# A change to a kernel

A Trainium2 kernel in raw Bass. Each change is traced through the code before it is run; then its result is given, and at the end why.

## The inputs

From the reference program:

~~~python
kernel_name = 'mk_decoder_postln_d1_seqx_r4_eae3f8'
~~~

The reference program's inputs, by name, type and shape:

~~~text
x: float32 [64, 128, 256]
ctx_768: float32 [64, 128, 192]
L0_attn_time_decay: float32 [256]
L0_attn_time_first: float32 [256]
L0_attn_Wk: float32 [256, 256]
L0_attn_Wv: float32 [256, 256]
L0_attn_Wr: float32 [256, 256]
L0_attn_Wo: float32 [256, 256]
L0_attn_ln_gamma: float32 [256]
L0_attn_ln_beta: float32 [256]
L0_xattn_Wq: float32 [256, 512]
L0_xattn_Wk: float32 [192, 512]
L0_xattn_Wv: float32 [192, 512]
L0_xattn_Wout: float32 [512, 256]
L0_xattn_bout: float32 [256]
L0_ffn_group_centroids: float32 [8, 256]
L0_ffn_expert_centroids: float32 [32, 256]
L0_ffn_bias: float32 [32]
L0_ffn_wg: float32 [32, 256, 512]
L0_ffn_wu: float32 [32, 256, 512]
L0_ffn_wd: float32 [32, 512, 256]
L0_ffn_sg: float32 [256, 512]
L0_ffn_su: float32 [256, 512]
L0_ffn_sd: float32 [512, 256]
~~~

## The kernel

This version passes the check below. Parts that the changes do not touch are left out, as marked.

~~~python
from contextlib import ExitStack
# ... lines 2 to 7 stand in the diff
ACT = mybir.ActivationFunctionType
AX = mybir.AxisListType
P = 128
B, T, D = 64, 128, 256
TG = 4
NG = B // TG
GW = TG * T
GX = TG * D
DC = D // P
# ... lines 17 to 20 left out
HID = 512
HC = HID // P
E, G, K = 32, 8, 4
# ... lines 24 to 31 stand in the diff
NEG = 1e9
def rows(x, g, j=0, n=TG):
    return x[:, bass.ds(g * GX + j * D, n * D)]
# ... lines 35 to 38 left out
ONE = 1
DMA = 16
def begin(eng, *counts, dma=()):
    for c in counts:
        eng.sem_inc(c, ONE)
    for c in dma:
        eng.sem_inc(c, DMA)
class Parts:
    def __init__(self, nc, ctx, tag):
        self.nc, self.ctx, self.tag = nc, ctx, tag
    def sb(self, name, shape, dt=F32):
        return self.ctx.enter_context(self.nc.sbuf_tensor(self.tag + name, shape, dt))
    def bank(self, name):
        return self.ctx.enter_context(self.nc.psum_tensor(self.tag + name, [P, 512], F32))
    def sem(self, name):
        return self.ctx.enter_context(self.nc.semaphore(self.tag + name))
# ... lines 55 to 58 left out
        zero, ones = p.sb("zero", [P, T]), p.sb("ones", [P, T])
# ... lines 60 to 64 left out
        fill, ident, sig, tri = p.sem("fill"), p.sem("ident"), p.sem("sig"), p.sem("tri")
# ... lines 66 to 69 left out
            def _(sp):
                with nc.allow_non_contiguous_dma(reason="short vectors"):
                    for dst, src in ((td, dram["td"]), (tf, dram["tf"]), (k.gam, dram["gam"]), (k.bet, dram["bet"])):
                        sp.dma_start(dst[:], src.rearrange("(c p) -> p c", p=P)).then_inc(vec_in, 16)
                sp.dma_start(cen[0:G, :], dram["gcen"]).then_inc(cen_in, 16)
                sp.dma_start(cen[G:G + E, :], dram["ecen"]).then_inc(cen_in, 16)
                sp.dma_start(k.ebias[:], dram["ebias"].rearrange("(a e) -> a e", a=1).to_broadcast([P, E])).then_inc(vec_in, 16)
                sp.dma_start(k.bout[:], dram["bout"].rearrange("(a e) -> a e", a=1).to_broadcast([P, D])).then_inc(vec_in, 16)
                sp.wait_ge(vec_in, 96)
# ... lines 79 to 99 left out
            def _(act):
                act.wait_ge(vec_in, 96)
                act.activation(k.td[:], td[:], ACT.Sigmoid).then_inc(sig, 1)
                act.activation(k.tf[:], tf[:], ACT.Sigmoid).then_inc(sig, 1)
# ... lines 104 to 130 left out
            def _(pe):
                pe.wait_ge(ident, 1)
                pe.wait_ge(cent, 4)
                for c in range(DC):
                    last = pe.transpose(tp[:, c * (G + E):(c + 1) * (G + E)], cen[:, c * P:(c + 1) * P],
                                        k.ident[0:G + E, 0:G + E])
                last.then_inc(cen_t, 1)
# ... lines 138 to 149 left out
        bank_t, bank_o = p.bank("t"), p.bank("o")
        bank = [{n: p.bank(f"{n}{c}") for n in "kvr"} for c in range(DC)]
        w_in, x_in = p.sem("w_in"), p.sem("x_in")
        stat_rdy, mv_rdy, ve_rdy, rs_rdy = p.sem("stat"), p.sem("mv"), p.sem("ve"), p.sem("rs")
        xn_rdy, t_done, xnt_rdy = p.sem("xn"), p.sem("t_done"), p.sem("xnt")
        kvr_done, kv_rdy, sr_rdy = p.sem("kvr"), p.sem("kv"), p.sem("sr")
        w_rdy, run_rdy, wkv_rdy, y_rdy = p.sem("w"), p.sem("run"), p.sem("wkv"), p.sem("y")
        o_done, h_rdy, stat2_rdy, mv2_rdy = p.sem("o_done"), p.sem("h"), p.sem("stat2"), p.sem("mv2")
# ... lines 158 to 172 left out
                def turn(g, c):
                    if c == 0:
                        pe.wait_ge(xn_rdy, ONE + g + 1)
                    pe.wait_ge(xnt_rdy, ONE + DC * g + c)
                    for j in range(TG):
                        last = pe.transpose(bank_t[:, j * P:(j + 1) * P], xn[:, j, c * P:(c + 1) * P], k.ident[:])
                    last.then_inc(t_done, 1)
# ... lines 180 to 222 left out
                def gate(g):
                    for c in range(DC):
                        act.wait_ge(kvr_done, ONE + 3 * DC * g + 3 * c + 1)
                        act.wait_ge(kv_rdy, ONE + DC * g + c)
                        act.activation(kc[:, c, :], bank[c]["k"][:], ACT.Copy).then_inc(kc_rdy, 1)
                        act.wait_ge(kvr_done, ONE + 3 * DC * g + 3 * c + 3)
                        act.wait_ge(y_rdy, ONE + DC * g)
                        act.activation(sr[:, c, :], bank[c]["r"][:], ACT.Sigmoid).then_inc(sr_rdy, 1)
# ... lines 231 to 331 left out
def attention_stage(nc, k, dram):
    with ExitStack() as ctx:
# ... lines 334 to 336 left out
        xs, xt = p.sb("xs", [P, TG, D]), p.sb("xt", [P, DC, GW])
# ... lines 338 to 342 left out
        ot = p.sb("ot", [P, IC, T])
        top, nbias = p.sb("top", [P, HEADS]), p.sb("nbias", [P, HEADS])
        den, rden = p.sb("den", [P, HEADS]), p.sb("rden", [P, HEADS])
        stat, mv = p.sb("stat", [P, TG, 6]), p.sb("mv", [P, TG, 2])
        ve, rs = p.sb("ve", [P, TG]), p.sb("rs", [P, TG])
        bank_a = [p.bank(f"a{i}") for i in range(2)]
        bank_s = [p.bank(f"s{i}") for i in range(2)]
        bank_t = [p.bank(f"t{i}") for i in range(2)]
        bank_v, bank_o = p.bank("v"), p.bank("o")
        w_in, wo_in = p.sem("w_in"), p.sem("wo_in")
        c_in = [p.sem(f"c_in{i}") for i in range(2)]
        a_done, a_out = p.sem("a_done"), p.sem("a_out")
        s_done, top_rdy, nb_rdy, e_rdy = p.sem("s_done"), p.sem("top"), p.sem("nb"), p.sem("e")
        rden_rdy, n_rdy, t_done, t_out = p.sem("rden"), p.sem("n"), p.sem("t_done"), p.sem("t_out")
        v_done, ot_rdy, o_done, h_rdy = p.sem("v_done"), p.sem("ot"), p.sem("o_done"), p.sem("h")
        xb_rdy, stat_rdy, mv_rdy, ve_rdy = p.sem("xb"), p.sem("stat"), p.sem("mv"), p.sem("ve")
        rs_rdy, x2_rdy, x2_out, xs_rdy = p.sem("rs"), p.sem("x2"), p.sem("x2_out"), p.sem("xs")
# ... lines 360 to 366 left out
        def groups(eng, slot, part):
# ... lines 368 to 371 left out
            with eng.Fori(0, (NG - 2) // 2) as i:
                for par in (1, 0):
                    g = 2 * i + (1 if par else 2)
                    for b in range(TG):
                        slot(g, par, b, lambda g=g, par=par, b=b: part(g + 1, 1 - par, b), False)
            for b in range(TG):
                slot(NG - 1, 1, b, lambda: None, False)
        with nc.Block() as block:
            @block.sync
            def _(sp):
                begin(sp, dma=(w_in, wo_in, *c_in, x2_out,))
                sp.dma_start(wq[:], dram["wq"].rearrange("(c p) n -> p c n", p=P)).then_inc(w_in, 16)
                sp.dma_start(wk[:], dram["wxk"].rearrange("(c p) n -> p c n", p=CC)).then_inc(w_in, 16)
                sp.dma_start(ct[0][:], ctx_d[:, :, 0:GW]).then_inc(c_in[0], 16)
                sp.dma_start(wv[:], dram["wxv"].rearrange("(c p) n -> p c n", p=CC)).then_inc(w_in, 16)
                sp.dma_start(wo[:], dram["wout"].rearrange("(c p) n -> p c n", p=P)).then_inc(wo_in, 16)
                sp.dma_start(ct[1][:], ctx_d[:, :, GW:2 * GW]).then_inc(c_in[1], 16)
                def store(g):
                    sp.wait_ge(x2_rdy, ONE + g + 1)
                    sp.dma_start(k.x2_d[bass.ds(g * GW, GW), :].rearrange("(b t) d -> t b d", b=TG),
                                 grouped(rows(k.x, g))).then_inc(x2_out, 16)
                with sp.Fori(0, (NG - 2) // 2) as i:
                    for par in range(2):
                        g = 2 * i + par
                        sp.wait_ge(a_done, ONE + NJ * (g + 1))
                        sp.dma_start(ct[par][:], ctx_d[:, :, bass.ds((g + 2) * GW, GW)]).then_inc(c_in[par], 16)
                        store(g)
                store(NG - 2)
                store(NG - 1)
                sp.wait_ge(x2_out, DMA + 16 * NG)
            @block.tensor
            def _(pe):
                begin(pe, a_done, s_done, t_done, v_done, o_done)
                def part(g, par, q):
                    for n in PARTS[q]:
# ... lines 407 to 471 left out
            def _(act):
                begin(act, e_rdy, t_out)
                def slot(g, par, b, fill, first):
# ... lines 475 to 485 left out
                    for r in range(2):
                        act.wait_ge(t_done, ONE + 2 * s + r + 1)
                        act.activation(prob_t[:, r * IC:(r + 1) * IC, :],
                                       bank_t[r][:].rearrange("p (m t) -> p m t", m=IC), ACT.Copy).then_inc(t_out, 1)
                groups(act, slot, lambda g, par, q: None)
            @block.gpsimd
            def _(pool):
                begin(pool, xs_rdy, xb_rdy, ve_rdy, rs_rdy)
                def stage(g):
                    pool.tensor_copy(xs[:], grouped(rows(k.x, g))).then_inc(xs_rdy, 1)
                    pool.tensor_tensor(grouped(rows(k.x, g)), grouped(rows(k.x, g)),
                                       k.bout[:, None, :].to_broadcast([P, TG, D]), ALU.add).then_inc(xb_rdy, 1)
# ... lines 498 to 571 left out
def router_stage(nc, k, dram):
    with ExitStack() as ctx:
        p = Parts(nc, ctx, "r_")
        xs, xt = p.sb("xs", [P, TG, D]), p.sb("xt", [P, DC, GW])
# ... lines 576 to 582 left out
        etop, eidx, esel = p.sb("etop", [P, TG, 8]), p.sb("eidx", [P, TG, 8], U32), p.sb("esel", [P, TG, K])
        dif, ex = p.sb("dif", [P, TG, K]), p.sb("ex", [P, TG, K])
        esum, er = p.sb("esum", [P, TG]), p.sb("er", [P, TG])
        hot, hit = p.sb("hot", [P, TG, K, E]), p.sb("hit", [P, TG, K, E])
        mask, sofar = p.sb("mask", [P, TG, E]), p.sb("sofar", [P, TG, E])
# ... lines 588 to 594 stand in the diff
        ssq_rdy, nrm_rdy, ex_rdy = p.sem("ssq"), p.sem("nrm"), p.sem("ex")
        step, mask_rdy, pos_rdy, slot_rdy = p.sem("step"), p.sem("mask"), p.sem("pos"), p.sem("slot")
        xs_rdy, posc_rdy, hand_rdy = p.sem("xs"), p.sem("posc"), p.sem("hand")
        scattered, dif_rdy, tok_rdy = p.sem("scattered"), p.sem("dif"), p.sem("tok")
        blank_rdy, blanked, half_rdy = p.sem("blank_rdy"), p.sem("blanked"), p.sem("half")
        STEPS = 29
        with nc.Block() as block:
            @block.sync
# ... lines 603 to 609 stand in the diff
                begin(pe, t_done, sc_done, p_done)
                with pe.Fori(0, NG) as g:
                    for c in range(DC):
                        pe.wait_ge(xs_rdy, ONE + g + 1)
                        pe.wait_ge(xt_rdy, ONE + DC * g)
# ... lines 615 to 675 left out
            def _(dve):
                begin(dve, step, mask_rdy, pos_rdy, slot_rdy, posc_rdy, dif_rdy)
                with dve.Fori(0, NG) as g:
                    done = [0]
                    def then(ins):
                        done[0] += 1
                        ins.then_inc(step, 1)
                        dve.wait_ge(step, ONE + STEPS * g + done[0])
# ... lines 684 to 731 left out
                    then(dve.tensor_copy(sofar[:, 0, :], k.count[:]))
                    for j in range(1, TG):
# ... lines 734 to 740 stand in the diff
                    then(dve.tensor_tensor(dif[:], ex[:], er[:, :, None].to_broadcast([P, TG, K]), ALU.mult))
                    dve.wait_ge(p_done, ONE + g + 1)
# ... lines 743 to 754 left out
                    dve.tensor_tensor(slot_i[:], far[:], base[:], ALU.add).then_inc(slot_rdy, 1)
                    dve.tensor_scalar(posc[:], pos[:], float(CAP - 1), None, ALU.min).then_inc(posc_rdy, 1)
                    dve.wait_ge(posc_rdy, ONE + g + 1)
# ... lines 758 to 938 stand in the diff
        wg, wu, wd = p.sb("wg", [P, DC, HID]), p.sb("wu", [P, DC, HID]), p.sb("wd", [P, HC, D])
        idx = [p.sb(f"idx{i}", [P, TG, K], I32) for i in range(2)]
        row = [p.sb(f"row{i}", [P, TG, K, D]) for i in range(2)]
        res = [p.sb(f"res{i}", [P, TG, D]) for i in range(2)]
        xs, xt = p.sb("xs", [P, TG, D]), p.sb("xt", [P, DC, GW])
        sg, ht = [p.sb(f"sg{i}", [P, GW]) for i in range(2)], p.sb("ht", [P, HC, GW])
        stat, mv = p.sb("stat", [P, TG, 6]), p.sb("mv", [P, TG, 2])
        ve, rs = p.sb("ve", [P, TG]), p.sb("rs", [P, TG])
        bank_t = [p.bank(f"t{i}") for i in range(2)]
        bank_g = [p.bank(f"g{i}") for i in range(2)]
        bank_u = [p.bank(f"u{i}") for i in range(2)]
        bank_d = [p.bank(f"d{i}") for i in range(2)]
        w_in, xs_rdy, idx_rdy = p.sem("w_in"), p.sem("xs"), p.sem("idx")
        row_in = [p.sem(f"row_in{i}") for i in range(2)]
        t_done, xt_rdy, g_done, u_done = p.sem("t_done"), p.sem("xt"), p.sem("g_done"), p.sem("u_done")
        sg_rdy, h_rdy, d_done, sum_rdy = p.sem("sg"), p.sem("h"), p.sem("d_done"), p.sem("sum")
        add_rdy, stat_rdy, mv_rdy, ve_rdy = p.sem("add"), p.sem("stat"), p.sem("mv"), p.sem("ve")
        rs_rdy, res_rdy = p.sem("rs"), p.sem("res")
        stored = [p.sem(f"stored{i}") for i in range(2)]
        out_d = dram["out"].rearrange("b t d -> t b d")
        with nc.Block() as block:
# ... lines 960 to 973 left out
            def _(pool):
                begin(pool, xs_rdy, idx_rdy, ve_rdy, rs_rdy)
                def fetch(g, i, a, first=False):
# ... lines 977 to 980 left out
                    pool.tensor_copy(idx[a][:].rearrange("p t q -> p (t q)"),
                                     k.slot[:, bass.ds(g * TG * K, TG * K)]).then_inc(idx_rdy, 1)
                    pool.wait_ge(idx_rdy, ONE + g + 1)
                    apart(pool, k.past_pool)
                    for j in range(TG):
                        for q in range(K):
                            pool.indirect_dma_start(row[a][:, j, q, :], None, k.out_d,
                                                    bass.IndirectOffsetOnAxis(ap=idx[a][:, j, q:q + 1], axis=0))\
                                .then_inc(row_in[a], 16)
                def rstd(g):
                    pool.wait_ge(mv_rdy, ONE + g + 1)
                    apart(pool, k.past_pool)
                    pool.tensor_scalar(ve[:], mv[:, :, 1], EPS, None, ALU.add).then_inc(ve_rdy, 1)
# ... lines 994 to 1005 left out
            def _(pe):
                begin(pe, t_done, g_done, u_done, d_done)
                def turn(g):
                    pe.wait_ge(xs_rdy, ONE + g + 1)
                    pe.wait_ge(xt_rdy, ONE + DC * g)
                    for c in range(DC):
                        for j in range(TG):
                            last = pe.transpose(bank_t[c][:, j * P:(j + 1) * P], xs[:, j, c * P:(c + 1) * P], k.ident[:])
                        last.then_inc(t_done, 1)
# ... lines 1015 to 1043 left out
            def _(act):
                begin(act, xt_rdy, sg_rdy)
                act.sem_inc(sg_rdy, 1)
                def turned(g):
                    act.wait_ge(u_done, ONE + HC * g)
                    for c in range(DC):
                        act.wait_ge(t_done, ONE + DC * g + c + 1)
                        act.activation(xt[:, c, :], bank_t[c][:], ACT.Copy).then_inc(xt_rdy, 1)
                def gate(g):
                    for m in range(HC):
                        act.wait_ge(g_done, ONE + HC * g + m + 1)
                        act.wait_ge(h_rdy, ONE + HC * g + m)
                        act.activation(sg[m % 2][:], bank_g[m % 2][:], ACT.Silu).then_inc(sg_rdy, 1)
                turned(0)
                with act.Fori(0, NG - 1) as g:
                    gate(g)
                    turned(g + 1)
                gate(NG - 1)
# ... lines 1062 to 1105 left out
def build(nc, dram):
    with ExitStack() as ctx:
        def sb(name, shape, dt=F32):
            return ctx.enter_context(nc.sbuf_tensor(name, shape, dt))
        k = Kept()
        k.x = sb("x", [P, B * D])
        k.ident, k.before, k.ones = sb("ident", [P, P]), sb("before", [P, P]), sb("ones", [P, P])
# ... lines 1113 to 1116 left out
        k.bout, k.ebias = sb("bout", [P, D]), sb("ebias", [P, E])
        k.cent, k.iota_e = sb("cent", [P, DC, G + E]), sb("iota_e", [P, E])
        k.tok, k.count = sb("tok", [P, TG], I32), sb("count", [P, E])
# ... lines 1120 to 1131 stand in the diff
    "x": "x", "td": "L0_attn_time_decay", "tf": "L0_attn_time_first", "gam": "L0_attn_ln_gamma",
    "bet": "L0_attn_ln_beta", "wq": "L0_xattn_Wq", "wxk": "L0_xattn_Wk", "wxv": "L0_xattn_Wv",
    "wout": "L0_xattn_Wout", "bout": "L0_xattn_bout", "gcen": "L0_ffn_group_centroids",
# ... lines 1135 to 1138 left out
def kernel(**inputs):
# ... lines 1140 to 1147 left out
    dram = {n: nc.dram_tensor(f"in_{n}", a.shape, mybir.dt.from_np(a.dtype), kind="ExternalInput").ap()
            for n, a in arrays.items()}
    dram["out"] = nc.dram_tensor("out_rows", (B, T, D), F32, kind="ExternalOutput").ap()
# ... lines 1151 to 1153 left out
~~~

## The check

Each version is built for the chip and then run in the instruction-level simulator with its race detector on. The run must end, and the outputs must be finite and agree with the reference within bounds. A version can fail by a data race, a semaphore race, a deadlock, NaN or inf, wrong values, a read of memory that it has not written, or a refusal by the build. The simulator fills memory that was never written with NaN and refuses most reads of bytes that still belong to an earlier tile.

## Change 1, to the kernel above

~~~diff
--- before.py
+++ after.py
@@ -2,6 +2,7 @@
 import concourse.bass as bass
 from concourse import mybir
 F32 = mybir.dt.float32
+F32R = mybir.dt.float32r
 I32 = mybir.dt.int32
 U32 = mybir.dt.uint32
 ALU = mybir.AluOpType
@@ -24,8 +25,11 @@
 EG = E // G
 NTOP = G // 2
 CAP = int(B * T / E * K * 1.25)
-ST = CAP // P
-SLOTS = E * CAP
+TI, RT = 4, 112
+SETW = TI * RT
+NSET = -(-CAP // SETW)
+ES = NSET * SETW
+SLOTS = E * ES
 FAR = 4 * SLOTS
 EPS = 1e-5
 SCALE = DH ** -0.5
@@ -588,7 +592,7 @@
         pos, kept, posc = p.sb("pos", [P, TG, K]), p.sb("kept", [P, TG, K]), p.sb("posc", [P, TG, K])
         base = p.sb("base", [P, TG, K])
         far, slot_i = p.sb("far", [P, TG, K]), p.sb("slot_i", [P, TG, K], I32)
-        blank = p.sb("blank", [P, SLOTS // P], I32)
+        blank = p.sb("blank", [RT, (SLOTS + SETW) // RT], I32)
         bank_t = [p.bank(f"t{i}") for i in range(2)]
         bank_s, bank_p = p.bank("s"), p.bank("p")
         t_done, xt_rdy, sc_done, p_done = p.sem("t_done"), p.sem("xt"), p.sem("sc_done"), p.sem("p_done")
@@ -603,7 +607,7 @@
             def _(sp):
                 begin(sp, dma=(blanked,))
                 sp.wait_ge(blank_rdy, ONE + 1)
-                sp.dma_start(k.slot_tok.rearrange("(p n) a -> p (n a)", p=P), blank[:]).then_inc(blanked, 16)
+                sp.dma_start(k.slot_tok.rearrange("(p n) a -> p (n a)", p=RT), blank[:]).then_inc(blanked, 16)
                 sp.wait_ge(blanked, DMA + 16)
             @block.tensor
             def _(pe):
@@ -734,7 +738,7 @@
                         then(dve.tensor_tensor(sofar[:, j, :], sofar[:, j - 1, :], mask[:, j - 1, :], ALU.add))
                     dve.tensor_tensor(k.count[:], sofar[:, TG - 1, :], mask[:, TG - 1, :], ALU.add)\
                        .then_inc(mask_rdy, 1)
-                    then(dve.tensor_scalar(base[:], esel[:], float(CAP), None, ALU.mult))
+                    then(dve.tensor_scalar(base[:], esel[:], float(ES), None, ALU.mult))
                     dve.wait_ge(ex_rdy, ONE + g + 1)
                     then(dve.tensor_reduce(esum[:], ex[:], AX.X, ALU.add))
                     then(dve.reciprocal(er[:], esum[:]))
@@ -758,181 +762,345 @@
                     dve.tensor_tensor(k.slot[:, bass.ds(g * TG * K, TG * K)].rearrange("p (t q) -> p t q", t=TG),
                                       posc[:], base[:], ALU.add).then_inc(hand_rdy, 1)
                     assert done[0] == STEPS, done[0]
+def plan_stage(nc, k):
+    with ExitStack() as ctx:
+        p = Parts(nc, ctx, "p_")
+        taken, n_items, more = p.sb("taken", [P, E]), p.sb("n_items", [P, E]), p.sb("more", [P, E])
+        ones, upto, whole = p.sb("ones", [P, E]), p.sb("upto", [P, E]), p.sb("whole", [P, E])
+        item, col, col_i = p.sb("item", [P, 1]), p.sb("col", [P, 4]), p.sb("col_i", [P, 4], I32)
+        bank = p.bank("n")
+        item_rdy, tot, step, listed, plan_in = (p.sem(n) for n in ("item", "tot", "step", "listed", "plan_in"))
+        with nc.Block() as block:
+            @block.tensor
+            def _(pe):
+                pe.matmul(bank[:, 0:E], k.ones[:], k.count[:], start=True, stop=True).then_inc(tot, 1)
+            @block.gpsimd
+            def _(pool):
+                pool.iota(item[:], pattern=[[0, 1]], base=0, channel_multiplier=1,
+                          allow_small_or_imprecise_dtypes=True).then_inc(item_rdy, 1)
+            @block.vector
+            def _(dve):
+                done = [0]
+                def then(ins):
+                    done[0] += 1
+                    ins.then_inc(step, 1)
+                    dve.wait_ge(step, done[0])
+                dve.wait_ge(tot, 1)
+                then(dve.tensor_scalar(taken[:], bank[:, 0:E], float(CAP), None, ALU.min))
+                then(dve.tensor_scalar(n_items[:], taken[:], 0.0, None, ALU.is_gt))
+                for s in range(1, NSET):
+                    then(dve.tensor_scalar(more[:], taken[:], float(s * SETW), None, ALU.is_gt))
+                    then(dve.tensor_tensor(n_items[:], n_items[:], more[:], ALU.add))
+                then(dve.memset(ones[:], 1.0))
+                then(dve.tensor_tensor_scan(upto[:], ones[:], n_items[:], 0.0, ALU.mult, ALU.add))
+                dve.wait_ge(item_rdy, 1)
+                then(dve.tensor_scalar(whole[:], upto[:], item[:, 0:1], None, ALU.is_le))
+                then(dve.tensor_reduce(col[:, 0:1], whole[:], AX.X, ALU.add))
+                then(dve.tensor_tensor(more[:], n_items[:], whole[:], ALU.mult))
+                then(dve.tensor_reduce(col[:, 1:2], more[:], AX.X, ALU.add))
+                then(dve.tensor_tensor(col[:, 2:3], item[:], col[:, 1:2], ALU.subtract))
+                then(dve.tensor_scalar(col[:, 2:3], col[:, 2:3], float(SETW), None, ALU.mult))
+                then(dve.tensor_scalar(col[:, 3:4], col[:, 0:1], float(ES), None, ALU.mult))
+                then(dve.tensor_tensor(col[:, 3:4], col[:, 3:4], col[:, 2:3], ALU.add))
+                then(dve.tensor_scalar(col_i[:, 0:1], col[:, 3:4], float(SLOTS), None, ALU.min))
+                then(dve.tensor_scalar(col_i[:, 1:2], col[:, 0:1], float(E - 1), None, ALU.min))
+                then(dve.tensor_copy(col_i[:, 2:3], upto[:, E - 1:E]))
+                dve.tensor_copy(col_i[:, 3:4], upto[:, E - 1:E]).then_inc(listed, 1)
+            @block.sync
+            def _(sp):
+                sp.wait_ge(listed, 1)
+                sp.dma_start(k.plan_d, col_i[:]).then_inc(plan_in, 16)
+                sp.wait_ge(plan_in, 16)
+                sp.dma_start(k.plan[:], k.plan_d.rearrange("w f -> (w f)").rearrange("(a n) -> a n", a=1))\
+                    .then_inc(plan_in, 16)
+                sp.wait_ge(plan_in, 32)
+def split_product(pe, out, chunks):
+    last = None
+    for n, ((lh, ll), (rh, rl)) in enumerate(chunks):
+        for t, (a, b) in enumerate(((lh, rh), (lh, rl), (ll, rh))):
+            last = pe.matmul(out, a, b, start=(n == 0 and t == 0), stop=(n == len(chunks) - 1 and t == 2))
+    return last
 def expert_stage(nc, k, dram):
     with ExitStack() as ctx:
         p = Parts(nc, ctx, "e_")
-        wg = [p.sb(f"wg{i}", [P, DC, HID]) for i in range(2)]
-        wu = [p.sb(f"wu{i}", [P, DC, HID]) for i in range(2)]
-        wd = [p.sb(f"wd{i}", [P, HC, D]) for i in range(2)]
-        tok = [p.sb(f"tok{i}", [P, ST], I32) for i in range(2)]
-        xg = [p.sb(f"xg{i}", [P, ST, D]) for i in range(2)]
-        xt = p.sb("xt", [P, DC, 512])
-        sg = [p.sb(f"sg{i}", [P, 512]) for i in range(2)]
-        ht = [p.sb(f"ht{i}", [P, HC, 512]) for i in range(2)]
-        out = [p.sb(f"out{i}", [P, ST, D]) for i in range(2)]
+        raw_g, raw_u, raw_d = p.sb("raw_g", [P, DC, HID]), p.sb("raw_u", [P, DC, HID]), p.sb("raw_d", [P, HC, D])
+        wg = [[p.sb(f"wg{i}{h}", [P, DC, HID], F32R) for h in "hl"] for i in range(2)]
+        wu = [[p.sb(f"wu{i}{h}", [P, DC, HID], F32R) for h in "hl"] for i in range(2)]
+        wd = [[p.sb(f"wd{i}{h}", [P, HC, D], F32R) for h in "hl"] for i in range(2)]
+        tok = [p.sb(f"tok{i}", [RT, TI], I32) for i in range(2)]
+        xg = [p.sb(f"xg{i}", [RT, TI, D]) for i in range(2)]
+        xt = [p.sb(f"xt{h}", [P, DC, SETW], F32R) for h in "hl"]
+        sg = [p.sb(f"sg{i}", [P, SETW]) for i in range(2)]
+        hid = [p.sb(f"hid{i}", [P, SETW]) for i in range(2)]
+        ht = [[p.sb(f"ht{i}{h}", [P, HC, SETW], F32R) for h in "hl"] for i in range(2)]
+        out = [p.sb(f"out{i}", [RT, TI, D]) for i in range(2)]
         bank_t = [p.bank(f"t{i}") for i in range(2)]
         bank_g = [p.bank(f"g{i}") for i in range(2)]
         bank_u = [p.bank(f"u{i}") for i in range(2)]
         bank_d = [p.bank(f"d{i}") for i in range(2)]
-        w_in = [p.sem(f"w_in{i}") for i in range(2)]
+        g_in, u_in, d_in = p.sem("g_in"), p.sem("u_in"), p.sem("d_in")
         tok_in = [p.sem(f"tok_in{i}") for i in range(2)]
         x_in = [p.sem(f"x_in{i}") for i in range(2)]
-        t_done, xt_rdy, g_done, u_done = p.sem("t_done"), p.sem("xt"), p.sem("g_done"), p.sem("u_done")
-        sg_rdy, h_rdy, d_done, out_rdy = p.sem("sg"), p.sem("h"), p.sem("d_done"), p.sem("out")
         stored = [p.sem(f"stored{i}") for i in range(2)]
-        SETS = [(0, 4), (4, 4), (8, 2)]
-        NS = len(SETS)
-        PAIRS = ST // 2
-        NE2 = E // 2
+        t_done, xh_rdy, xl_rdy = p.sem("t_done"), p.sem("xh"), p.sem("xl")
+        g_done, u_done, d_done = p.sem("g_done"), p.sem("u_done"), p.sem("d_done")
+        sg_rdy, hid_rdy, hh_rdy, hl_rdy = p.sem("sg"), p.sem("hid"), p.sem("hh"), p.sem("hl")
+        wh_rdy, wl_rdy, out_rdy = p.sem("wh"), p.sem("wl"), p.sem("out")
+        dh_rdy, dl_rdy = p.sem("dh"), p.sem("dl")
+        ROUNDS = E * NSET // 2
+        NP = TI // 2
         gate_d = dram["eg"].rearrange("e (c p) n -> p e c n", p=P)
         up_d = dram["eu"].rearrange("e (c p) n -> p e c n", p=P)
         down_d = dram["ed"].rearrange("e (c p) n -> p e c n", p=P)
-        tok_d = k.slot_tok.rearrange("(e p n) a -> p e (n a)", e=E, p=P)
-        out_d = k.out_d.rearrange("(e p n) d -> p e (n d)", e=E, p=P)
-        WS = 3
-        down_before = [sum(n // 2 for _, n in SETS[:s]) for s in range(NS + 1)]
-        def sets(i):
-            return [(NS * a + s, a, first, n) for a in range(2) for s, (first, n) in enumerate(SETS)]
+        PIECES = [(raw_g, wg, 0), (raw_g, wg, 1), (raw_u, wu, 0), (raw_u, wu, 1)]
+        assert len(PIECES) == HC == 4 and DC == 2
+        def items_of(eng):
+            return eng.value_load(k.plan[0:1, 2:3], min_val=1, max_val=E * NSET)
+        def rounds(eng, first, again, skipped):
+            n = items_of(eng)
+            first()
+            with eng.Fori(1, ROUNDS) as i:
+                with eng.If(i * 2 < n):
+                    again(i)
+                with eng.Else():
+                    for c, by in skipped:
+                        eng.sem_inc(c, by)
         with nc.Block() as block:
             @block.sync
             def _(sp):
-                begin(sp, dma=(*w_in, *stored,))
-                def load(e, a):
+                begin(sp, dma=(g_in, u_in, d_in, *stored))
+                def load(w):
+                    e = sp.value_load(k.plan[0:1, bass.ds(w * 4 + 1, 1)], min_val=0, max_val=E - 1)
                     def one(d):
                         return d[:, bass.ds(e, 1), :, :].rearrange("p a c n -> p (a c) n")
-                    for dst, src in ((wg, gate_d), (wu, up_d), (wd, down_d)):
-                        sp.dma_start(dst[a][:], one(src)).then_inc(w_in[a], 16)
-                def store(i, a):
-                    sp.wait_ge(out_rdy, ONE + 2 * PAIRS * i + PAIRS * (a + 1) + 1)
-                    sp.dma_start(out_d[:, bass.ds(2 * i + a, 1), :].rearrange("p a n -> p (a n)"),
-                                 out[a][:].rearrange("p n d -> p (n d)")).then_inc(stored[a], 16)
-                load(0, 0)
-                load(1, 1)
-                with sp.Fori(0, NE2 - 1) as i:
-                    for a in range(2):
-                        sp.wait_ge(d_done, ONE + 2 * PAIRS * i + PAIRS * (a + 1) + 1)
-                        load(2 * i + 2 + a, a)
-                        store(i, a)
+                    later = not isinstance(w, int) or w > 0
+                    if later:
+                        sp.wait_ge(wl_rdy, ONE + HC * w - 2)
+                    sp.dma_start(raw_g[:], one(gate_d)).then_inc(g_in, 16)
+                    if later:
+                        sp.wait_ge(wl_rdy, ONE + HC * w)
+                    sp.dma_start(raw_u[:], one(up_d)).then_inc(u_in, 16)
+                    if later:
+                        sp.wait_ge(dl_rdy, ONE + HC * w)
+                    sp.dma_start(raw_d[:], one(down_d)).then_inc(d_in, 16)
+                def store(w, a):
+                    start = sp.value_load(k.plan[0:1, bass.ds(w * 4, 1)], min_val=0, max_val=SLOTS)
+                    sp.wait_ge(out_rdy, ONE + NP * (w + 1))
+                    sp.dma_start(k.out_d[bass.ds(start, SETW), :].rearrange("(p n) d -> p n d", n=TI), out[a][:])\
+                        .then_inc(stored[a], 16)
+                def first():
+                    load(0)
+                    load(1)
+                    load(2)
+                    store(0, 0)
+                def again(i):
+                    load(2 * i + 1)
+                    store(2 * i - 1, 1)
+                    load(2 * i + 2)
+                    store(2 * i, 0)
+                rounds(sp, first, again, [(stored[0], 16), (stored[1], 16)])
+                n = items_of(sp)
+                last = (n + 1) // 2 * 2 - 1
+                start = sp.value_load(k.plan[0:1, bass.ds(last * 4, 1)], min_val=0, max_val=SLOTS)
+                sp.wait_ge(out_rdy, ONE + NP * 2 * ROUNDS)
+                sp.dma_start(k.out_d[bass.ds(start, SETW), :].rearrange("(p n) d -> p n d", n=TI), out[1][:])\
+                    .then_inc(stored[1], 16)
+                sp.wait_ge(d_in, DMA + 16 * (last + 2))
                 for a in range(2):
-                    store(NE2 - 1, a)
-                for a in range(2):
-                    sp.wait_ge(stored[a], DMA + 16 * NE2)
+                    sp.wait_ge(stored[a], DMA + 16 * ROUNDS)
             @block.gpsimd
             def _(pool):
-                def gather(i, a, first):
-                    if not first:
-                        pool.wait_ge(t_done, ONE + DC * NS * (2 * i - 1 + a))
-                    pool.dma_start(tok[a][:], tok_d[:, bass.ds(2 * i + a, 1), :].rearrange("p a n -> p (a n)"))\
+                begin(pool, dl_rdy)
+                def gather(w, a, i):
+                    start = pool.value_load(k.plan[0:1, bass.ds(w * 4, 1)], min_val=0, max_val=SLOTS)
+                    if not isinstance(i, int) or i:
+                        pool.wait_ge(t_done, ONE + DC * (w - 1))
+                    pool.dma_start(tok[a][:], k.slot_tok[bass.ds(start, SETW), :].rearrange("(p n) a -> p (n a)", n=TI))\
                         .then_inc(tok_in[a], 16)
                     pool.wait_ge(tok_in[a], 16 * (i + 1))
                     apart(pool, k.past_pool)
-                    for n in range(ST):
+                    for n in range(TI):
                         pool.indirect_dma_start(xg[a][:, n, :], None, k.x2_d,
                                                 bass.IndirectOffsetOnAxis(ap=tok[a][:, n:n + 1], axis=0))\
                             .then_inc(x_in[a], 16)
-                for a in range(2):
-                    gather(0, a, True)
-                with pool.Fori(1, NE2) as i:
-                    for a in range(2):
-                        gather(i, a, False)
+                def down_low(w, par):
+                    if not isinstance(w, int) or w >= 2:
+                        pool.wait_ge(d_done, ONE + NP * (w - 1))
+                    for m in range(HC):
+                        pool.wait_ge(dh_rdy, ONE + HC * w + m + 1)
+                        pool.tensor_tensor(wd[par][1][:, m, :], raw_d[:, m, :], wd[par][0][:, m, :].bitcast(F32),
+                                           ALU.subtract).then_inc(dl_rdy, 1)
+                def first():
+                    gather(0, 0, 0)
+                    gather(1, 1, 0)
+                    down_low(0, 0)
+                    gather(2, 0, 1)
+                    down_low(1, 1)
+                def again(i):
+                    gather(2 * i + 1, 1, i)
+                    down_low(2 * i, 0)
+                    gather(2 * i + 2, 0, i + 1)
+                    down_low(2 * i + 1, 1)
+                rounds(pool, first, again, [(dl_rdy, 2 * HC)])
             @block.tensor
             def _(pe):
                 begin(pe, t_done, g_done, u_done, d_done)
-                pe.sem_inc(d_done, 1)
-                def turn(i, q, a, first, n):
-                    if first == 0:
-                        pe.wait_ge(x_in[a], 16 * ST * (i + 1))
-                    pe.wait_ge(xt_rdy, ONE + DC * (2 * NS * i + q))
+                def turn(w, a, i):
+                    pe.wait_ge(x_in[a], 16 * TI * (i + 1))
+                    if not isinstance(w, int) or w:
+                        pe.wait_ge(xl_rdy, ONE + DC * w)
                     for c in range(DC):
-                        for j in range(n):
-                            last = pe.transpose(bank_t[c][:, j * P:(j + 1) * P],
-                                                xg[a][:, first + j, c * P:(c + 1) * P], k.ident[:])
+                        for n in range(TI):
+                            last = pe.transpose(bank_t[c][:, n * RT:(n + 1) * RT],
+                                                xg[a][:, n, c * P:(c + 1) * P], k.ident[0:RT, 0:RT])
                         last.then_inc(t_done, 1)
-                def up(i, q, a, first, n):
-                    if first == 0:
-                        pe.wait_ge(w_in[a], DMA + 16 * WS * (i + 1))
-                    pe.wait_ge(xt_rdy, ONE + DC * (2 * NS * i + q + 1))
+                def up(w, a):
+                    pe.wait_ge(xl_rdy, ONE + DC * (w + 1))
+                    pe.wait_ge(wl_rdy, ONE + HC * (w + 1))
                     for m in range(HC):
-                        job = HC * (2 * NS * i + q) + m
-                        for w, bank, used, done in ((wg, bank_g, sg_rdy, g_done), (wu, bank_u, h_rdy, u_done)):
-                            pe.wait_ge(used, ONE + job)
-                            for c in range(DC):
-                                last = pe.matmul(bank[m % 2][:, 0:n * P], w[a][:, c, m * P:(m + 1) * P],
-                                                 xt[:, c, 0:n * P], start=(c == 0), stop=(c == DC - 1))
-                            last.then_inc(done, 1)
-                def down(i, q, a, first, n):
-                    pe.wait_ge(h_rdy, ONE + HC * (2 * NS * i + q + 1) + 1)
-                    for j in range(0, n, 2):
-                        job = 2 * PAIRS * i + PAIRS * a + (first + j) // 2
-                        pe.wait_ge(out_rdy, ONE + job)
-                        for t in range(2):
-                            for c in range(HC):
-                                last = pe.matmul(bank_d[((first + j) // 2 + PAIRS * a) % 2][:, t * D:(t + 1) * D],
-                                                 ht[q % 2][:, c, (j + t) * P:(j + t + 1) * P], wd[a][:, c, :],
-                                                 start=(c == 0), stop=(c == HC - 1))
+                        job = HC * w + m
+                        for wt, bank, used, done in ((wg, bank_g, sg_rdy, g_done), (wu, bank_u, hid_rdy, u_done)):
+                            if not isinstance(job, int) or job >= 2:
+                                pe.wait_ge(used, ONE + job - 1)
+                            cols = slice(m * P, (m + 1) * P)
+                            split_product(pe, bank[m % 2][:, 0:SETW],
+                                          [((wt[a][0][:, c, cols], wt[a][1][:, c, cols]),
+                                            (xt[0][:, c, :], xt[1][:, c, :])) for c in range(DC)]).then_inc(done, 1)
+                def down(w, a):
+                    pe.wait_ge(hl_rdy, ONE + HC * (w + 1))
+                    pe.wait_ge(dl_rdy, ONE + HC * (w + 1))
+                    for h in range(NP):
+                        if not isinstance(w, int) or w:
+                            pe.wait_ge(out_rdy, ONE + NP * (w - 1) + h + 1)
+                        for t in (2 * h, 2 * h + 1):
+                            rows_ = slice(t * RT, (t + 1) * RT)
+                            last = split_product(pe, bank_d[h][0:RT, (t % 2) * D:(t % 2 + 1) * D],
+                                                 [((ht[a][0][:, c, rows_], ht[a][1][:, c, rows_]),
+                                                   (wd[a][0][:, c, :], wd[a][1][:, c, :])) for c in range(HC)])
                         last.then_inc(d_done, 1)
-                with pe.Fori(0, NE2) as i:
-                    every = sets(i)
-                    turn(i, *every[0])
-                    for q, s in enumerate(every):
-                        up(i, *s)
-                        if q + 1 < len(every):
-                            turn(i, *every[q + 1])
-                        if q:
-                            down(i, *every[q - 1])
-                    down(i, *every[-1])
+                def first():
+                    turn(0, 0, 0)
+                    up(0, 0)
+                    turn(1, 1, 0)
+                    up(1, 1)
+                    turn(2, 0, 1)
+                    down(0, 0)
+                def again(i):
+                    up(2 * i, 0)
+                    turn(2 * i + 1, 1, i)
+                    down(2 * i - 1, 1)
+                    up(2 * i + 1, 1)
+                    turn(2 * i + 2, 0, i + 1)
+                    down(2 * i, 0)
+                rounds(pe, first, again, [(t_done, 2 * DC), (g_done, 2 * HC), (u_done, 2 * HC), (d_done, 2 * NP)])
+                down(2 * ROUNDS - 1, 1)
             @block.scalar
             def _(act):
-                begin(act, xt_rdy, sg_rdy)
-                act.sem_inc(sg_rdy, 1)
-                def turned(i, q, a, first, n):
-                    act.wait_ge(u_done, ONE + HC * (2 * NS * i + q))
+                begin(act, xh_rdy, sg_rdy, hh_rdy, wh_rdy, dh_rdy)
+                def weights_high(w, par, m):
+                    raw, high, c = PIECES[m]
+                    if m in (0, 2):
+                        act.wait_ge(g_in if m == 0 else u_in, DMA + 16 * (w + 1))
+                        if not isinstance(w, int) or w >= 2:
+                            act.wait_ge(u_done, ONE + HC * (w - 1))
+                    act.activation(high[par][0][:, c, :], raw[:, c, :], ACT.Copy).then_inc(wh_rdy, 1)
+                def down_high(w, par, m):
+                    if m == 0:
+                        act.wait_ge(d_in, DMA + 16 * (w + 1))
+                        if not isinstance(w, int) or w >= 2:
+                            act.wait_ge(d_done, ONE + NP * (w - 1))
+                    act.activation(wd[par][0][:, m, :], raw_d[:, m, :], ACT.Copy).then_inc(dh_rdy, 1)
+                def turned(w):
+                    if not isinstance(w, int) or w:
+                        act.wait_ge(u_done, ONE + HC * w)
                     for c in range(DC):
-                        act.wait_ge(t_done, ONE + DC * (2 * NS * i + q) + c + 1)
-                        act.activation(xt[:, c, 0:n * P], bank_t[c][:, 0:n * P], ACT.Copy).then_inc(xt_rdy, 1)
-                def gate(i, q, a, first, n):
+                        act.wait_ge(t_done, ONE + DC * w + c + 1)
+                        act.activation(xt[0][:, c, :], bank_t[c][:, 0:SETW], ACT.Copy).then_inc(xh_rdy, 1)
+                def hidden_high(w, a, m):
+                    act.wait_ge(hid_rdy, ONE + HC * w + m + 1)
+                    if m == 0 and (not isinstance(w, int) or w >= 2):
+                        act.wait_ge(d_done, ONE + NP * (w - 1))
+                    act.activation(ht[a][0][:, m, :], hid[m % 2][:], ACT.Copy).then_inc(hh_rdy, 1)
+                def item(w, a):
                     for m in range(HC):
-                        job = HC * (2 * NS * i + q) + m
+                        job = HC * w + m
                         act.wait_ge(g_done, ONE + job + 1)
-                        act.wait_ge(h_rdy, ONE + job)
-                        act.activation(sg[m % 2][:, 0:n * P], bank_g[m % 2][:, 0:n * P], ACT.Silu).then_inc(sg_rdy, 1)
-                with act.Fori(0, NE2) as i:
-                    every = sets(i)
-                    turned(i, *every[0])
-                    for q, s in enumerate(every):
-                        gate(i, *s)
-                        if q + 1 < len(every):
-                            turned(i, *every[q + 1])
+                        if not isinstance(job, int) or job >= 2:
+                            act.wait_ge(hid_rdy, ONE + job - 1)
+                        act.activation(sg[m % 2][:], bank_g[m % 2][:, 0:SETW], ACT.Silu).then_inc(sg_rdy, 1)
+                        weights_high(w + 1, 1 - a, m)
+                        down_high(w, a, m)
+                        if m:
+                            hidden_high(w, a, m - 1)
+                    hidden_high(w, a, HC - 1)
+                    turned(w + 1)
+                def first():
+                    for m in range(HC):
+                        weights_high(0, 0, m)
+                    turned(0)
+                    item(0, 0)
+                    item(1, 1)
+                def again(i):
+                    item(2 * i, 0)
+                    item(2 * i + 1, 1)
+                rounds(act, first, again, [(xh_rdy, 2 * DC), (sg_rdy, 2 * HC), (hh_rdy, 2 * HC), (wh_rdy, 2 * HC),
+                                           (dh_rdy, 2 * HC)])
             @block.vector
             def _(dve):
-                begin(dve, h_rdy, out_rdy)
-                dve.sem_inc(h_rdy, 1)
-                dve.sem_inc(out_rdy, 1)
-                def hidden(i, q, a, first, n):
-                    before = PAIRS * ((q - 2) // NS) + down_before[(q - 2) % NS + 1]
-                    dve.wait_ge(d_done, ONE + 2 * PAIRS * i + before + 1)
+                begin(dve, xl_rdy, hid_rdy, hl_rdy, wl_rdy, out_rdy)
+                def weights_low(w, par, m):
+                    raw, parts, c = PIECES[m]
+                    dve.wait_ge(wh_rdy, ONE + HC * w + m + 1)
+                    dve.tensor_tensor(parts[par][1][:, c, :], raw[:, c, :], parts[par][0][:, c, :].bitcast(F32),
+                                      ALU.subtract).then_inc(wl_rdy, 1)
+                def turned(w):
+                    for c in range(DC):
+                        dve.wait_ge(xh_rdy, ONE + DC * w + c + 1)
+                        dve.tensor_tensor(xt[1][:, c, :], bank_t[c][:, 0:SETW], xt[0][:, c, :].bitcast(F32),
+                                          ALU.subtract).then_inc(xl_rdy, 1)
+                def hidden_low(w, a, m):
+                    dve.wait_ge(hh_rdy, ONE + HC * w + m + 1)
+                    dve.tensor_tensor(ht[a][1][:, m, :], hid[m % 2][:], ht[a][0][:, m, :].bitcast(F32),
+                                      ALU.subtract).then_inc(hl_rdy, 1)
+                def item(w, a):
                     for m in range(HC):
-                        job = HC * (2 * NS * i + q) + m
-                        dve.wait_ge(sg_rdy, ONE + job + 2)
+                        job = HC * w + m
+                        dve.wait_ge(sg_rdy, ONE + job + 1)
                         dve.wait_ge(u_done, ONE + job + 1)
-                        dve.tensor_tensor(ht[q % 2][:, m, 0:n * P], sg[m % 2][:, 0:n * P], bank_u[m % 2][:, 0:n * P],
-                                          ALU.mult).then_inc(h_rdy, 1)
-                def copied(i, q, a, first, n):
-                    if first == 0:
+                        if not isinstance(job, int) or job >= 2:
+                            dve.wait_ge(hl_rdy, ONE + job - 1)
+                        dve.tensor_tensor(hid[m % 2][:], sg[m % 2][:], bank_u[m % 2][:, 0:SETW], ALU.mult)\
+                           .then_inc(hid_rdy, 1)
+                        weights_low(w + 1, 1 - a, m)
+                        if m:
+                            hidden_low(w, a, m - 1)
+                    hidden_low(w, a, HC - 1)
+                    turned(w + 1)
+                def copied(w, a, i):
+                    if not isinstance(i, int) or i:
                         dve.wait_ge(stored[a], DMA + 16 * i)
-                    for j in range(0, n, 2):
-                        t = first + j
-                        dve.wait_ge(d_done, ONE + 2 * PAIRS * i + PAIRS * a + t // 2 + 2)
-                        dve.tensor_copy(out[a][:, t:t + 2, :],
-                                        bank_d[(t // 2 + PAIRS * a) % 2][:].rearrange("p (t d) -> p t d", t=2))\
-                           .then_inc(out_rdy, 1)
-                with dve.Fori(0, NE2) as i:
-                    every = sets(i)
-                    for q, s in enumerate(every):
-                        hidden(i, *s)
-                        if q:
-                            copied(i, *every[q - 1])
-                    copied(i, *every[-1])
+                    for h in range(NP):
+                        dve.wait_ge(d_done, ONE + NP * w + h + 1)
+                        dve.tensor_copy(out[a][:, 2 * h:2 * h + 2, :],
+                                        bank_d[h][0:RT, :].rearrange("p (t d) -> p t d", t=2)).then_inc(out_rdy, 1)
+                def first():
+                    for m in range(HC):
+                        weights_low(0, 0, m)
+                    turned(0)
+                    item(0, 0)
+                    item(1, 1)
+                    copied(0, 0, 0)
+                def again(i):
+                    item(2 * i, 0)
+                    copied(2 * i - 1, 1, i - 1)
+                    item(2 * i + 1, 1)
+                    copied(2 * i, 0, i)
+                rounds(dve, first, again, [(xl_rdy, 2 * DC), (hid_rdy, 2 * HC), (hl_rdy, 2 * HC), (wl_rdy, 2 * HC),
+                                           (out_rdy, 2 * NP)])
+                dve.wait_ge(d_done, ONE + NP * 2 * ROUNDS)
+                for h in range(NP):
+                    dve.tensor_copy(out[1][:, 2 * h:2 * h + 2, :],
+                                    bank_d[h][0:RT, :].rearrange("p (t d) -> p t d", t=2)).then_inc(out_rdy, 1)
 def combine_stage(nc, k, dram):
     with ExitStack() as ctx:
         p = Parts(nc, ctx, "f_")
@@ -1120,12 +1288,15 @@
         k.gate, k.slot = sb("gate", [P, B * K]), sb("slot", [P, B * K], I32)
         k.past_dve, k.past_pool = (ctx.enter_context(nc.semaphore(n)) for n in ("past_dve", "past_pool"))
         k.x2_d = nc.dram_tensor("x2_rows", [B * T, D], F32).ap()
-        k.out_d = nc.dram_tensor("expert_rows", [SLOTS, D], F32).ap()
-        k.slot_tok = nc.dram_tensor("slot_token", [SLOTS, 1], I32).ap()
+        k.out_d = nc.dram_tensor("expert_rows", [SLOTS + SETW, D], F32).ap()
+        k.plan = sb("plan", [1, 4 * P], I32)
+        k.plan_d = nc.dram_tensor("item_list", [P, 4], I32).ap()
+        k.slot_tok = nc.dram_tensor("slot_token", [SLOTS + SETW, 1], I32).ap()
         setup_stage(nc, k, dram)
         mixer_stage(nc, k, dram)
         attention_stage(nc, k, dram)
         router_stage(nc, k, dram)
+        plan_stage(nc, k)
         expert_stage(nc, k, dram)
         combine_stage(nc, k, dram)
 _AS_THEY_ARE = {
~~~

### Trace

1. The hunks in order.
 - F32R is added.
 - Constants: CAP = 1280, SETW = 448, NSET = 3, ES = 1344, SLOTS = 43008.
 - Router: `blank` becomes [112, 388], the blanking DMA uses p=RT, and `base` is scaled by ES.
 - New `plan_stage` fills `k.plan` through `k.plan_d`, using one PSUM bank.
 - `split_product` issues three F32R matmuls per chunk.
 - `expert_stage` is rewritten around items w, with `rounds` (first, Fori 1..47 with If/Else) and tails after it on SP, PE and DVE.
 - `out_d` and `slot_tok` now have SLOTS + SETW rows. `k.plan` and `k.plan_d` are new.

2. Shapes. SLOTS + SETW = 43456 = 112 * 388, so the blanking DMA covers `slot_tok` exactly. A kept slot is below e*1344 + 1280, inside its expert. The memset of `blank` and the bounds check of the scatter are in left-out lines, so nothing is claimed about them. Gather and store both use `(p n)` with n=TI, so token order and row order agree.

3. Plan values. `k.ones` against `k.count` gives totals on every partition. The scan computes 1*state + n_items, a running sum. For item 0, `whole` counts experts with upto <= 0, so an empty expert 0 is skipped. An item beyond n gets col0 = 32, start clamped to 43008 and expert clamped to 31. Rows read reach w = 96, below 128. The `then` waits order each DVE step, `listed` follows the last copy, and `plan_in` 16 then 32 separates write from reload. Closed.

4. Space in the expert stage, per partition: raw 12288, split weights 49152, tok 32, xg 8192, xt 7168, sg and hid 7168, ht 28672, out 8192, together 120864. With `k.x` at 65536 that is 186400, against about 212992 usable. The printed kept tensors add a few KiB, so the margin is wide. Eight banks are used, each [P, 512].

5. PSUM groups. In `down`, t = 2h completes before t = 2h+1 starts in the same bank. The second start clears bits of a finished group only, as the Trainium skill's PSUM page describes. The product hh + hl + lh is a sound split. The `bitcast(F32)` lows read the rounded highs after `wh_rdy`, `xh_rdy`, `hh_rdy` or `dh_rdy`.

6. First trips, for deadlock. SP `load(1)` waits wl >= 1+4-2 = 3, two pieces of item 0, then wl >= 5 and dl >= 5. `load(2)` waits wl >= 7, then 9, and dl >= 9. ACT `item(1)` needs g_in and u_in of load 2, both issued before SP blocks on dl 9. Pool `down_low(1, 1)` follows `gather(2, 0, 1)`, which needs t_done >= 3 from `turn(0)`. PE `turn(2)` needs xl >= 5, from `turned(1)` inside DVE `item(0)`. Then `down(0)`, `copied(0)`, `store(0, 0)` run. Round 1 likewise: `load(3)`, then `store(1, 1)` after `copied(1, 1, 0)`, then `load(4)`. No cycle appears.

7. Reuse of buffers in a middle trip. `sg` waits hid of job-2, `hid` waits hl of job-2, and `bank_g`/`bank_u` wait sg/hid of job-2. `xt` waits u_done 4w, `bank_t` waits xl 2w, and `wg`/`wu` wait u_done for w-2. `wd` and `ht` wait d_done for w-2. `raw_g`, `raw_u` and `raw_d` wait the lows, which themselves follow the highs. `tok` and `xg` wait t_done for w-2. All close.

8. Totals at the end. d_done: NP + 47*2*NP + NP = 192 plus ONE, which meets `ONE + NP * 2 * ROUNDS`. hl and dl reach 384 = HC*96. out_rdy before the tail is 191, and PE's last wait at h = 1 is 1+188+2 = 191. For n = 94, last = 93; for n = 95, last = 95; loads number last+2. The counts agree.

9. Are the skipped increments safe? After the last real round PE does `sem_inc` on t_done, g_done, u_done and d_done. DVE `copied(2i, 0, i)` may still wait for `d_done` of `down(2i)`. The Trainium skill warns that an increment on a sequencer-only instruction can fire while a matmul is in flight. Whether `sem_inc` is of that kind is not shown, so this remains a possible semaphore race. DVE's out_rdy increments towards SP's store have the same doubt.

10. `out[a]` reuse. In the loop, `copied(w, a, i)` runs `dve.wait_ge(stored[a], DMA + 16 * i)` before overwriting. For a = 1 at round i the call is `copied(2 * i - 1, 1, i - 1)`, requiring i-1 finished stores: items 1 to 2i-3. SP then issues `store(2 * i - 1, 1)`, a DMA that reads `out[1]`.

11. The tail on DVE: `dve.wait_ge(d_done, ONE + NP * 2 * ROUNDS)` and then `dve.tensor_copy(out[1][:, 2 * h:2 * h + 2, :], ...)`. There is no wait on `stored[1]`. With the last real round i = 47, item 93 was copied into `out[1]` under stored[1] >= 16+16*46, which covers items 1 to 91 only. The tail overwrites `out[1]` with item 95. Does anything else order the store of 93 before it?

12. Candidate chains into that d_done: PE's last `down` waits hl_rdy (DVE), dl_rdy (Pool) and out_rdy (DVE). None waits on stored[1]. `copied(94, 0, 47)` waits stored[0] >= 16+16*47, whose latest store is item 92, issued before the store of 93. SP's waits on stored come after its own final store.

13. One indirect path: `load(96)` is issued on SP after the store of 93, and ACT waits its g_in and u_in in `item(95)`, which DVE follows. That gives issue order plus completion of a later DMA. The DMA page says completion is not FIFO per issuing engine, and that nothing orders DMAs across the 16 engines; only the first DMA's own semaphore does. So the store's read of `out[1]` and the tail's write stay unordered.

14. It does not depend on n: for any n above 2 some real round stores an odd item and the tail rewrites `out[1]`. With 32768 assignments over 32 experts capped at 1280, n exceeds 2 by far. Skipped rounds make it no safer, since Else only raises stored[1] by SP itself.

15. Weighing. The certain gap is the missing `stored[1]` wait before the DVE tail, an unordered write over a DMA read in SBUF, which a race detector should report even where timing leaves the bytes right. The skipped increments of step 9 are only possible trouble. Arithmetic, space and waits otherwise trace clean. The forecast is a data race on `out[1]`; the main doubt is whether the detector credits the later loads on the same queue.

Verdict before the run: it fails with a data race (chance of passing: 27 in 100).

### Result

The version failed with a semaphore race.

~~~text
SemaphoreRace: SP (I-3742) waits for semaphore $212 e_dl >= 233, which can be met by Pool (I-4052) (incremented it to 230), Pool (I-4056) (incremented it to 231), Pool (I-4060) (incremented it to 232), Pool (I-4064) (incremented it to 233) and also by Pool (I-4066) (incremented it to 241): on hardware the wait may pass after either.
~~~

## Trying a fix

Step 9 found it: Pool's `Else` adds 8 to `e_dl`, reaching 241, unordered after the subtracts reaching 233, item 58's threshold on SP. Every skipping engine shares this; each must first await its counter's total, which one place in `rounds` supplies. Step 11's missing `stored[1]` wait is mended too.

~~~diff
--- before.py
+++ after.py
@@ -864,5 +864,6 @@
                     again(i)
                 with eng.Else():
-                    for c, by in skipped:
+                    for c, by, base in skipped:
+                        eng.wait_ge(c, i * by + base)
                         eng.sem_inc(c, by)
         with nc.Block() as block:
@@ -899,5 +900,5 @@
                     load(2 * i + 2)
                     store(2 * i, 0)
-                rounds(sp, first, again, [(stored[0], 16), (stored[1], 16)])
+                rounds(sp, first, again, [(stored[0], 16, DMA), (stored[1], 16, DMA - 16)])
                 n = items_of(sp)
                 last = (n + 1) // 2 * 2 - 1
@@ -942,5 +943,5 @@
                     gather(2 * i + 2, 0, i + 1)
                     down_low(2 * i + 1, 1)
-                rounds(pool, first, again, [(dl_rdy, 2 * HC)])
+                rounds(pool, first, again, [(dl_rdy, 2 * HC, ONE)])
             @block.tensor
             def _(pe):
@@ -993,5 +994,6 @@
                     turn(2 * i + 2, 0, i + 1)
                     down(2 * i, 0)
-                rounds(pe, first, again, [(t_done, 2 * DC), (g_done, 2 * HC), (u_done, 2 * HC), (d_done, 2 * NP)])
+                rounds(pe, first, again, [(t_done, 2 * DC, ONE + DC), (g_done, 2 * HC, ONE), (u_done, 2 * HC, ONE),
+                                          (d_done, 2 * NP, ONE - NP)])
                 down(2 * ROUNDS - 1, 1)
             @block.scalar
@@ -1044,6 +1046,6 @@
                     item(2 * i, 0)
                     item(2 * i + 1, 1)
-                rounds(act, first, again, [(xh_rdy, 2 * DC), (sg_rdy, 2 * HC), (hh_rdy, 2 * HC), (wh_rdy, 2 * HC),
-                                           (dh_rdy, 2 * HC)])
+                rounds(act, first, again, [(xh_rdy, 2 * DC, ONE + DC), (sg_rdy, 2 * HC, ONE), (hh_rdy, 2 * HC, ONE),
+                                           (wh_rdy, 2 * HC, ONE + HC), (dh_rdy, 2 * HC, ONE)])
             @block.vector
             def _(dve):
@@ -1096,6 +1098,7 @@
                     item(2 * i + 1, 1)
                     copied(2 * i, 0, i)
-                rounds(dve, first, again, [(xl_rdy, 2 * DC), (hid_rdy, 2 * HC), (hl_rdy, 2 * HC), (wl_rdy, 2 * HC),
-                                           (out_rdy, 2 * NP)])
+                rounds(dve, first, again, [(xl_rdy, 2 * DC, ONE + DC), (hid_rdy, 2 * HC, ONE), (hl_rdy, 2 * HC, ONE),
+                                           (wl_rdy, 2 * HC, ONE + HC), (out_rdy, 2 * NP, ONE - NP)])
+                dve.wait_ge(stored[1], DMA + 16 * (ROUNDS - 1))
                 dve.wait_ge(d_done, ONE + NP * 2 * ROUNDS)
                 for h in range(NP):
~~~

Each skipped increment now follows every earlier increment of its counter, so no wait can pass on it early. At round 29 Pool waits for 233 before adding 8. The new risk is a wrong base, which would deadlock or leave the race: one item ahead adds DC or HC, one behind subtracts NP, and `stored[1]` trails by one store. The waits concern only the engine's own work, so no cycle arises. A hidden fault elsewhere remains the larger doubt. Chance of passing: 74 in 100.

The patched version passed the check.

The run confirms that the new waits remove the reported race and that the bases neither deadlock nor give wrong values; the patched version was not run on a chip. The waits before `sem_inc` cure the fault and give up only the skipping engines' freedom to run ahead of their own work. Not every skipping engine shared the fault, as the try says: SP reaches its `Else` only after `store(2 * i, 0)` has waited for `out_rdy`, which DVE raises after its own waits on `stored` in the loop, and SP's final waits count every increment, so SP's two new waits are not needed. Nor do all the new waits concern only the engine's own work: DVE's tail waits for SP's stores, but SP issues those stores without needing the tail, so no cycle arises there either. The `stored[1]` wait, not tested alone, is not proven needed: the loads issued after that store likely give the order already.

## Why change 1 failed

The deciding rule is on the Trainium skill's PSUM page: sem ops run on the sequencer, which waits only for earlier instructions to be dispatched. Before the change no round was skipped, so each count that the loops raise and an engine waits for rode on the operation that produced it. A chip is exposed too (not run): SP could reload `raw_d` while Pool still reads it for item 57, which is a real item only if n = 58. DVE could likewise copy `bank_d` for item 56, which is real in either case, before PE's `down` of it has finished.

The trace in hindsight. Step 9 reached the right lines but left them as "a possible semaphore race", saying of `sem_inc`, "is of that kind is not shown". The PSUM page lists sem ops among sequencer-only instructions. The step also never took Pool's `(dl_rdy, 2 * HC)` against SP's wait on `dl_rdy`; adding the skipped 8 to a count still short of SP's threshold would have shown it. Step 7 closed `raw_d` on "the lows" without counting the Else branch as a second producer.

Steps 11 to 14 argued that the missing `stored[1]` wait is a race, and step 15 called it certain and made it the forecast, with the other waits "clean"; the run reported a different fault. Step 13 had found the chain through a later load but dismissed it. Completion is not FIFO, yet within one ring a later packet's write comes after an earlier packet's read. Store (112 rows) and loads (128 partitions) each spread over 16 engines, and `weights_high` waits for the full count of `g_in`, so the store's read of `out[1]` is likely over before the tail. The patched version adds the wait all the same, so its pass does not decide the point.

Step 11's last real round of 47 needs n of at least 95; here it is 28.

To carry over. Where a skipped branch makes up semaphore counts with `sem_inc`, take each wait that does not count the made-up increment. If the increment could help to meet that wait in place of one which the wait counted, it must be ordered after that wait, or after the increments which the wait counted. Program order does not give the second against engine-attached increments, since the sequencer's increment can land before them; a wait for the outstanding ones on the same engine does.
